# A change to a kernel

A Trainium2 kernel in raw Bass. Each change is traced through the code before it is run; then its result is given, and at the end why.

## The inputs

From the reference program:

~~~python
kernel_name = 'mk_seq_preln_d2_jaxref_r4_b30a8e'
~~~

The reference program's inputs, by name, type and shape:

~~~text
L0_attn_X: float32 [8, 512, 256]
L0_attn_W_Q: float32 [256, 256]
L0_attn_W_K: float32 [256, 256]
L0_attn_W_V: float32 [256, 256]
L0_ffn_Wr: float32 [8, 256]
L0_ffn_br: float32 [8]
L0_ffn_W1: float32 [8, 1024, 256]
L0_ffn_b1: float32 [8, 1024]
L0_ffn_W2: float32 [8, 256, 1024]
L0_ffn_b2: float32 [8, 256]
L1_attn_Wqkv: float32 [768, 256]
L1_attn_Wo: float32 [256, 256]
L1_ffn_wqkv: float32 [2, 256, 1536]
L1_ffn_q_scale: float32 [2, 64]
L1_ffn_k_scale: float32 [2, 64]
L1_ffn_wo: float32 [2, 512, 256]
L1_ffn_ln_g: float32 [2, 256]
L1_ffn_ln_b: float32 [2, 256]
L1_ffn_w1: float32 [2, 256, 1364]
L1_ffn_b1: float32 [2, 1364]
L1_ffn_w2: float32 [2, 682, 256]
L1_ffn_b2: float32 [2, 256]
~~~

## The kernel

This version passes the check below. Parts that the changes do not touch are left out, as marked.

~~~python
from contextlib import ExitStack
import numpy as np
import concourse.bass as bass
from concourse import mybir
F32 = mybir.dt.float32
F32R = mybir.dt.float32r
BF16 = mybir.dt.bfloat16
I32 = mybir.dt.int32
U32 = mybir.dt.uint32
ALU = mybir.AluOpType
ACT = mybir.ActivationFunctionType
AX = mybir.AxisListType.X
P = 128
B, L, D = 8, 512, 256
NT = L // P
DC = D // P
NS = 2
PAIRS = B // NS
TOK = B * L
TILES = TOK // P
EXPERTS, FF = 8, 1024
# ... lines 22 to 28 stand in the diff
    def __init__(self, eng, sem):
        self.eng, self.sem, self.n = eng, sem, 0
    def mark(self, ins):
        self.n += 1
        ins.then_inc(self.sem, 1)
        return self.n
    def step(self, ins):
        self.eng.wait_ge(self.sem, self.mark(ins))
    def wait(self, n):
        self.eng.wait_ge(self.sem, n)
def tile_stats(dve, chain, parts, stats, t):
    for i, src in enumerate(parts(t)):
        last = chain.mark(dve.bn_stats(stats[:, t, 6 * i:6 * i + 6], src))
    return last
def row_stats(dve, chain, var_ready, parts, stats, mv, ve, done=0):
    for t in range(done, NT):
        last = tile_stats(dve, chain, parts, stats, t)
# ... lines 46 to 48 left out
        last = chain.mark(dve.bn_aggr(mv[:, t, :], stats[:, t, 0:6 * n]))
    chain.wait(last)
    dve.tensor_scalar(ve[:, :], mv[:, :, 1], EPS, None, ALU.add).then_inc(var_ready, 1)
# ... lines 52 to 56 left out
def phase_attn0(nc, g):
    with ExitStack() as ctx:
        def sb(name, shape, dt=F32):
            return ctx.enter_context(nc.sbuf_tensor(f"a_{name}", shape, dt))
# ... lines 61 to 63 left out
        def sem(name):
            sems.append(ctx.enter_context(nc.semaphore(f"a_{name}", num=LOOP_SEMS + len(sems))))
            return sems[-1]
        def sem2(name):
            return [sem(f"{name}{s}") for s in range(NS)]
# ... lines 69 to 71 left out
        wr = sb("wr", [P, DC, EXPERTS])
        br = sb("br", [P, EXPERTS])
        xpos = sb("xpos", [P, 4, L])
        decay = sb("decay", [P, 7 * P])
        rows_of = [stream("rows", [P, NT, D]), stream("other_rows", [P, NT, D])]
        xn = stream("xn", [P, NT, D])
        xnT = stream("xnT", [P, DC, L])
        qT, kT = stream("qT", [P, DC, L]), stream("kT", [P, DC, L])
# ... lines 80 to 85 stand in the diff
        ve, rstd = stream("ve", [P, NT]), stream("rstd", [P, NT])
        nmax, rsum, rinv = stream("nmax", [P, NT]), stream("rsum", [P, NT]), stream("rinv", [P, NT])
        bank = [[ctx.enter_context(nc.psum_tensor(f"bank{s}{i}", [P, L], F32)) for i in range(4)]
# ... lines 89 to 94 stand in the diff
        xn_ready, xnT_psum, xnT_ready = sem2("xn_ready"), sem2("xnT_psum"), sem2("xnT_ready")
        qk_psum, qk_mults, qk_ready = sem2("qk_psum"), sem2("qk_mults"), sem2("qk_ready")
        v_psum, v_ready = sem2("v_psum"), sem2("v_ready")
        scores_ready, nmax_ready, probs_ready = sem2("scores_ready"), sem2("nmax_ready"), sem2("probs_ready")
# ... lines 99 to 106 left out
        with nc.Block() as block:
            @block.sync
            def _(sp):
                def load(pair):
                    for s in range(NS):
                        if pair >= 2:
                            sp.wait_ge(x_moved[s], 16 * (pair - 1))
                            sp.wait_ge(x2_ready[s], (pair - 1) * NT)
                        sp.dma_start(rows_of[pair % 2][s][:], g.X[pair * NS + s].rearrange("(t p) n -> p t n", p=P)).then_inc(x_in[s], 16)
                load(0)
                for pair in range(PAIRS):
                    sp.wait_ge(qk_psum[0], pair * 2 + 1)
                    if pair + 1 < PAIRS:
# ... lines 120 to 132 stand in the diff
                def first_stats(s, pair):
                    rows = rows_of[pair % 2][s]
                    dve.wait_ge(x_in[s], 16 * (pair + 1))
                    row_stats(dve, chain, var_ready[s], lambda t: [rows[:, t, :]], stats[s], mv[s], ve[s])
                def first_norm(s, pair):
                    rows = rows_of[pair % 2][s]
                    for ins in normalised_rows(dve, rstd_ready[s], pair + 1, lambda t: [rows[:, t, :]], mv[s], rstd[s],
# ... lines 140 to 146 left out
                for pair in range(PAIRS):
                    x = rows_of[pair % 2]
                    def rotate(s, i):
                        dve.wait_ge(qk_psum[s], pair * 2 + i + 1)
                        even, odd = bank[s][2 * i], bank[s][2 * i + 1]
# ... lines 152 to 157 stand in the diff
                        dve.wait_ge(scores_ready[s], pair * NT + qt + 1)
                        dve.tensor_reduce(nmax[s][:, qt:qt + 1], bank[s][qt % 2][:], AX, ALU.max, negate=True)\
                           .then_inc(nmax_ready[s], 1)
                    def decayed(s, qt):
# ... lines 162 to 164 left out
                        dve.tensor_tensor(probsT[s][:].rearrange("p a b -> p (a b)"), bank[s][2][:],
                                          decay[:, qt * P:qt * P + L], ALU.mult).then_inc(probsT_ready[s], 1)
                    def residual(s, qt):
                        chain.step(dve.reciprocal(rinv[s][:, qt:qt + 1], rsum[s][:, qt:qt + 1]))
                        dve.wait_ge(o_psum[s], pair * NT + qt + 1)
                        dve.scalar_tensor_tensor(x[s][:, qt, :], bank[s][3][:, 0:D], rinv[s][:, qt:qt + 1],
                                                 x[s][:, qt, :], ALU.mult, ALU.add).then_inc(x1_ready[s], 1)
                    def second_stats(s):
                        dve.wait_ge(x1_ready[s], pair * NT + NT)
# ... lines 174 to 180 stand in the diff
                            rotate(s, i)
                    for qt in range(NT + 1):
                        for s in range(NS):
                            if qt < NT:
# ... lines 185 to 189 left out
                                residual(s, qt - 1)
                        if pair + 1 < PAIRS and qt < NT:
                            if qt < NS:
                                first_stats(qt, pair + 1)
# ... lines 194 to 199 stand in the diff
                    for s in range(NS):
                        dve.wait_ge(logits_psum[s], pair + 1)
                        tile = (pair * NS + s) * NT
                        dve.tensor_tensor(g.logits[:, tile:tile + NT, :],
                                          bank[s][2][:, 0:NT * EXPERTS].rearrange("p (t e) -> p t e", e=EXPERTS),
                                          br[:].unsqueeze(1).to_broadcast([P, NT, EXPERTS]), ALU.add).then_inc(logits_read[s], 1)
            @block.gpsimd
            def _(pool):
# ... lines 208 to 213 left out
                pool.memset(g.minus_half[:], -0.5).then_inc(g.pool_consts, 1)
                pool.memset(g.zrow[:], 0.0).then_inc(g.pool_consts, 1)
                pool.wait_ge(g.pool_consts, 2)
                for s in range(NS):
                    first_power(s, 0)
                for pair in range(PAIRS):
                    for i, dst in enumerate([qT, kT]):
                        for s in range(NS):
                            for j, op in enumerate([ALU.subtract, ALU.add]):
                                pool.wait_ge(qk_mults[s], pair * 8 + 4 * i + 2 * j + 2)
                                pool.tensor_tensor(dst[s][:, j, :], prods[s][:, 2 * j, :], prods[s][:, 2 * j + 1, :], op)\
                                    .then_inc(qk_ready[s], 1)
# ... lines 226 to 231 left out
            def _(act):
# ... lines 233 to 240 left out
                for pair in range(PAIRS):
# ... lines 242 to 256 left out
                    for s in range(NS):
                        for c in range(DC):
                            act.wait_ge(x2T_psum[s], pair * DC + c + 1)
                            act.activation(x2T[s][:, c, :], bank[s][2 + c][:], ACT.Copy).then_inc(x2T_ready[s], 1)
            @block.tensor
            def _(pe):
# ... lines 263 to 272 left out
                for pair in range(PAIRS):
# ... lines 274 to 291 left out
                    def scores(s, qt):
                        if qt == 0:
                            pe.wait_ge(qk_ready[s], pair * 4 + 4)
# ... lines 295 to 316 left out
                        last.then_inc(o_psum[s], 1)
                    def second_transposes(s):
                        pe.wait_ge(x1_ready[s], pair * NT + NT)
                        for c in range(DC):
# ... lines 321 to 328 stand in the diff
                        for t in range(NT):
                            for c in range(DC):
                                last = pe.matmul(bank[s][2][:, t * EXPERTS:(t + 1) * EXPERTS], x2T[s][:, c, t * P:(t + 1) * P],
# ... lines 332 to 361 left out
        with nc.Block() as block:
            @block.sync
            def _(sp):
                for s in range(NS):
                    sp.wait_ge(x_moved[s], 16 * PAIRS)
class Shared:
    def __init__(self, nc, ctx):
        self.nc, self.ctx = nc, ctx
    def take(self, v):
        self.X, self.W_Q, self.W_K, self.W_V, self.WrT, self.br = v["X"], v["W_Q"], v["W_K"], v["W_V"], v["WrT"], v["br"]
        self.W1T, self.W2T, self.b1T, self.b2d = v["W1T"], v["W2T"], v["b1T"], v["b2d"]
# ... lines 373 to 375 left out
        self.xpos0, self.decay, self.ranks, self.iota = v["xpos0"], v["decay"], v["ranks"], v["iota"]
        self.rope1, self.rope2 = v["rope1"], v["rope2"]
        self.ident_d, self.shift_d, self.mask_d = v["ident_d"], v["shift_d"], v["mask_d"]
    def once(self, name):
        return self.ctx.enter_context(self.nc.semaphore(name))
    def keep(self, name, shape, dt=F32):
        return self.ctx.enter_context(self.nc.sbuf_tensor(name, shape, dt))
def phase_route(nc, g):
    TE = TILES * EXPERTS
# ... lines 385 to 428 stand in the diff
                step(dve.tensor_scalar(order[:], iota[:, 0:EXPERTS], -1.0, float(EXPERTS), ALU.mult, ALU.add))
# ... lines 430 to 467 stand in the diff
            return ctx.enter_context(nc.sbuf_tensor(f"m_{name}", shape, dt))
        sems = []
        def sem(name):
            sems.append(ctx.enter_context(nc.semaphore(f"m_{name}", num=LOOP_SEMS + len(sems))))
            return sems[-1]
        XB = 4
        xs = sb("xs", [P, XB, D])
        xsT = sb("xsT", [P, 2, DC, P])
# ... lines 476 to 484 stand in the diff
        x_in = [sem(f"xs_in{i}") for i in range(XB)]
        xT_psum, xT_ready, w1_staged = sem("xT_psum"), sem("xT_ready"), sem("w1_staged")
        h_psum, h_ready, y_psum, y_ready = sem("h_psum"), sem("h_ready"), sem("y_psum"), sem("y_ready")
        y_out = [sem(f"y_out{i}") for i in range(2)]
        sem_range = range(sems[0].num, sems[-1].num + 1)
        def owner_of(eng, j):
            return eng.value_load(g.owner[0:1, j:j + 1], min_val=0, max_val=EXPERTS - 1)
        with nc.Block() as block:
            @block.sync
            def _(sp):
                def store(j):
# ... lines 496 to 510 stand in the diff
                def stage_w1(j):
                    owner[j % 3] = owner_of(dve, j)
                    e = bass.ds(owner[j % 3], 1)
                    if j >= 2:
                        dve.wait_ge(h_ready, 2 * (j - 1))
                    dve.tensor_copy(w1s[j % 2].unsqueeze(1), g.w1[:, e]).then_inc(w1_staged, 1)
                    dve.tensor_copy(b1s[:, j % 2, :].unsqueeze(1), g.b1[:, e, :]).then_inc(w1_staged, 1)
                def finish(j):
                    dve.wait_ge(y_psum, j + 1)
                    if j >= 2:
                        dve.wait_ge(y_out[j % 2], 16 * (j // 2))
                    dve.tensor_tensor(y[:, j % 2, :].unsqueeze(1), y_bank[j % 2][:, 0:D].unsqueeze(1),
                                      g.b2[:, bass.ds(owner[j % 3], 1), :], ALU.add).then_inc(y_ready, 1)
                dve.wait_ge(g.w1_in, 16 * (EXPERTS + 1))
                dve.wait_ge(g.w2_in, 16 * (EXPERTS + 1))
                for j in range(2):
                    stage_w1(j)
                for j in range(SLOTS):
                    if j + 2 < SLOTS:
                        stage_w1(j + 2)
                    finish(j)
            @block.scalar
            def _(act):
                def xT_out(j):
                    act.wait_ge(xT_psum, j + 1)
                    if j >= 2:
                        act.wait_ge(h_psum, 2 * (j - 1))
                    act.activation(xsT[:, j % 2].rearrange("p c n -> p (c n)"), xT_bank[j % 2][:, 0:DC * P], ACT.Copy)\
                       .then_inc(xT_ready, 1)
                xT_out(0)
                for j in range(SLOTS):
                    if j + 1 < SLOTS:
                        xT_out(j + 1)
                    act.wait_ge(w1_staged, 2 * (j + 1))
                    if j >= 2:
                        act.wait_ge(y_psum, j - 1)
                    for h in range(2):
                        act.wait_ge(h_psum, 2 * j + h + 1)
                        for f in range(4):
                            last = act.activation(hT[:, j % 2, 4 * h + f, :], h_bank[2 * (j % 2) + h][:, f, :], ACT.Relu,
                                                  bias=b1s[:, j % 2, 4 * h + f:4 * h + f + 1])
                        last.then_inc(h_ready, 1)
            @block.tensor
            def _(pe):
                owner = [None] * 2
                def flip(j):
                    pe.wait_ge(x_in[j % XB], 16 * (j // XB + 1))
# ... lines 558 to 561 left out
                    last.then_inc(xT_psum, 1)
# ... lines 563 to 582 left out
                pe.wait_ge(g.w1_in, 16 * (EXPERTS + 1))
                pe.wait_ge(g.w2_in, 16 * (EXPERTS + 1))
# ... lines 585 to 596 left out
def phase_attn1(nc, g):
    with ExitStack() as ctx:
        def sb(name, shape, dt=F32):
            return ctx.enter_context(nc.sbuf_tensor(f"c_{name}", shape, dt))
# ... lines 601 to 603 left out
        def sem(name):
            sems.append(ctx.enter_context(nc.semaphore(f"c_{name}", num=LOOP_SEMS + len(sems))))
            return sems[-1]
        def sem2(name):
            return [sem(f"{name}{s}") for s in range(NS)]
# ... lines 609 to 635 left out
        bank = [[ctx.enter_context(nc.psum_tensor(f"cbank{s}{i}", [P, L], F32)) for i in range(4)]
                for s in range(NS)]
# ... lines 638 to 643 left out
        x_in, row_copied, y0_ready = sem2("cx_in"), sem2("row_copied"), sem2("y0_ready")
        var2_ready, rstd2_ready = sem2("cvar2"), sem2("crstd2")
        x2_ready, dve_chain, var_ready, rstd_ready = sem2("x2_ready"), sem("c_chain"), sem2("cvar"), sem2("crstd")
# ... lines 647 to 652 left out
        nmax_high, nmax_split, nmaxT_psum, nmaxT_ready = sem("nmax_high"), sem("nmax_split"), sem("nmaxT_psum"), sem("nmaxT_ready")
        nmax_rows = [sem2(f"nmax_rows{i}") for i in range(2)]
        turned_scores, banned_out, pv_done, o_ready = sem2("turned_scores"), sem2("banned_out"), sem("pv_done"), sem("o_ready")
        oT_psum, oT_ready, raw_ready, raw_psum = sem2("oT_psum"), sem2("oT_ready"), sem("raw_ready"), sem("raw_psum")
# ... lines 657 to 660 left out
        LAG = 3
# ... lines 662 to 680 left out
        def gather(pool, s, pair):
            for t in range(NT):
                pool.indirect_dma_start(rows_of[pair % 2][s][:, t, :], None, g.ys_d,
                                        bass.IndirectOffsetOnAxis(ap=rowb[s][:, t:t + 1], axis=0)).then_inc(y_in[s], 16)
        with nc.Block() as block:
            @block.sync
            def _(sp):
                for s in range(NS):
                    sp.dma_start(came[s][:], g.x1_d[s].rearrange("(t p) n -> p t n", p=P)).then_inc(first_in, 16)
                sp.dma_start(w[:], g.Wqkv1T.rearrange("(c p) n -> p c n", p=P)).then_inc(c_in, 16)
                sp.dma_start(rope[:], g.rope1).then_inc(c_in, 16)
                for s in range(NS):
                    sp.dma_start(wo[s][:], g.Wo1T[s].rearrange("(c p) n -> p c n", p=P)).then_inc(c_in, 16)
                sp.wait_ge(first_in, 16 * NS)
                sp.wait_ge(c_in, 64)
            @block.gpsimd
            def _(pool):
                for s in range(NS):
                    pool.tensor_copy(rowb[s][:], g.row_of[:, s * NT:(s + 1) * NT]).then_inc(row_first, 1)
                pool.wait_ge(row_first, NS)
                for s in range(NS):
                    gather(pool, s, 0)
            @block.vector
            def _(dve):
                dve.tensor_copy(identr[:], g.ident[:]).then_inc(c_set, 1)
                for s in range(NS):
                    dve.memset(v[s][:], 0.0).then_inc(c_set, 1)
                for s in range(NS):
                    dve.wait_ge(c_set, 1 + NS)
                    dve.memset(v[s][:, :, :, DH1:DH1 + 1], 1.0).then_inc(c_set, 1)
                for s in range(NS):
                    dve.memset(qhl[s][:, :, 2, :].bitcast(F32), 0.0).then_inc(c_set, 1)
                    dve.memset(khl[s][:, :, 2, 2:DH1].bitcast(F32), 0.0).then_inc(c_set, 1)
                    dve.memset(khl[s][:, :, 2, 0:2].bitcast(F32), 1.0).then_inc(c_set, 1)
                dve.memset(nmax_hl[:].bitcast(F32), 0.0).then_inc(c_set, 1)
                dve.wait_ge(c_set, 2 + 5 * NS)
        with nc.Block() as block:
            @block.sync
            def _(sp):
                for pair in range(PAIRS):
                    for s in range(NS):
                        if pair + 1 < PAIRS:
                            sp.wait_ge(xnT_psum[s], pair * DC + DC)
                            sp.dma_start(came[s][:], g.x1_d[pair * NS + (NS + s)].rearrange("(t p) n -> p t n", p=P)).then_inc(x_in[s], 16)
                    for c in range(CHUNKS):
                        sp.wait_ge(nmaxT_ready, pair * CHUNKS + c + 1)
                        for s in range(NS):
                            for i in range(2):
                                h, row = head(s, c, i), 2 * (2 * s + i)
                                r = 64 * (h % 2) + 2 * DH1
                                sp.dma_start(qT[s][r:r + 2, h // 2, :].bitcast(F32), nmaxT[row:row + 2, c % 2, :].bitcast(F32)).then_inc(nmax_rows[c % 2][s], 16)
                    for s in range(NS):
                        sp.wait_ge(x3_ready[s], pair * NT + NT)
                        sp.dma_start(g.x3_d[pair * NS + s].rearrange("(t p) n -> p t n", p=P), rows_of[pair % 2][s][:]).then_inc(x_stored[s], 16)
                    for s in range(NS):
                        sp.wait_ge(y0_ready[s], pair * NT + NT)
                        sp.dma_start(g.y_d[0][pair * NS + s].rearrange("(t p) n -> p t n", p=P), y0[s]).then_inc(y_stored[s], 16)
            @block.gpsimd
            def _(pool):
                for pair in range(PAIRS):
# ... lines 741 to 749 left out
                    def low_q(s, t):
                        pool.wait_ge(high_ready[s], pair * (2 * NT) + 2 * t + 1)
                        src, high = cosed[s][:, 0:D].rearrange("p (h d) -> p h d", d=DH1), qhl[s][:, :, 0, :]
                        pool.tensor_tensor(qhl[s][:, :, 1, :], src, high.bitcast(F32), ALU.subtract).then_inc(q_split[s], 1)
                    for t in range(NT):
                        for s in range(NS):
                            pool.wait_ge(turned[s], pair * (3 * NT) + 3 * (t + 1))
                            pool.tensor_tensor(cosed[s][:], cosed[s][:], sined[s][:], ALU.add).then_inc(rotated[s], 1)
# ... lines 758 to 760 left out
                    if pair + 1 < PAIRS:
                        for s in range(NS):
                            pool.wait_ge(y_in[s], (pair + 1) * (16 * NT))
                            first = (pair + 1) * (NS * NT) + s * NT
                            pool.tensor_copy(rowb[s][:], g.row_of[:, first:first + NT]).then_inc(row_copied[s], 1)
# ... lines 766 to 770 left out
                    def split_maxima(c):
# ... lines 772 to 779 left out
                        pool.tensor_tensor(low, src, high.bitcast(F32), ALU.subtract).then_inc(nmax_split, 1)
# ... lines 781 to 800 left out
            def _(dve):
                chain = Chain(dve, dve_chain)
                for pair in range(PAIRS):
                    x = rows_of[pair % 2]
                    def first_norm(trip):
                        rows = rows_of[trip % 2]
                        for s in range(NS):
                            if trip:
                                dve.wait_ge(x_in[s], trip * 16)
# ... lines 810 to 898 left out
            def _(act):
# ... lines 900 to 958 left out
            def _(pe):
# ... lines 960 to 1107 left out
        with nc.Block() as block:
            @block.sync
            def _(sp):
                for s in range(NS):
                    sp.wait_ge(x_stored[s], 16 * PAIRS)
                    sp.wait_ge(y_stored[s], 16 * PAIRS)
# ... lines 1114 to 1117 left out
UC = (HID + P - 1) // P
def phase_layers(nc, g):
    LAYERS = 2
    TRIPS = LAYERS * PAIRS
    with ExitStack() as ctx:
        def sb(name, shape, dt=F32):
            return ctx.enter_context(nc.sbuf_tensor(f"l_{name}", shape, dt))
        def stream(name, shape, dt=F32):
            return [sb(f"{name}{s}", shape, dt) for s in range(NS)]
        def paired(name, shape, other, other_shape):
            offset = -(-nc.sbuf_base // 32) * 32
            first = sb(name, shape)
# ... lines 1130 to 1134 left out
        def sem(name):
            sems.append(ctx.enter_context(nc.semaphore(f"l_{name}", num=LOOP_SEMS + len(sems))))
            return sems[-1]
# ... lines 1138 to 1144 left out
        w2_raw, w2 = weight("w2", [P, UC, D])
        wo = sb("wo", [P, HP2, D])
        b1 = sb("b1", [P, 2, UC])
        b2 = sb("b2", [P, D])
# ... lines 1149 to 1177 left out
        bank = [[turned_banks[:, s, :] if i == 2 else ctx.enter_context(nc.psum_tensor(f"l_bank{s}{i}", [P, L], F32)) for i in range(4)]
                for s in range(NS)]
# ... lines 1180 to 1196 left out
        w2_psum, y2_ready, x_in, xadded = sem2("w2_psum"), sem2("y2_ready"), sem2("x_in"), sem2("xadded")
# ... lines 1198 to 1208 left out
        LAG = 3
# ... lines 1210 to 1214 left out
        def rows(c):
# ... lines 1216 to 1242 left out
        with nc.Block() as block:
            @block.sync
            def _(sp):
                for dst, src in first_loads(0):
                    sp.dma_start(dst, src).then_inc(w_in, 16)
                for s in range(NS):
                    sp.dma_start(came[s][:], g.y_d[0][s].rearrange("(t p) n -> p t n", p=P)).then_inc(first_in, 16)
                for dst, src in split_loads(0) + late_loads(0):
                    sp.dma_start(dst, src).then_inc(late_in, 16)
                sp.wait_ge(first_in, 16 * NS)
            @block.vector
            def _(dve):
                for s in range(NS):
                    dve.memset(yT[s][:, 1, 0:1].bitcast(F32), 0.0)
                dve.wait_ge(w_in, FIRST_ALL)
                for k in range(TABLES):
                    table(dve, k).then_inc(w_set, 1)
                dve.wait_ge(w_high, 1)
                dve.tensor_tensor(wqkv[0][:], wqkv_raw[:], wqkv[1][:].bitcast(F32), ALU.subtract).then_inc(w_set, 1)
                dve.wait_ge(w_set, TABLES + 1)
            @block.scalar
            def _(act):
                act.wait_ge(w_in, FIRST_ALL)
                act.activation(wqkv[1][:], wqkv_raw[:], ACT.Copy).then_inc(w_high, 1)
        with nc.Block() as block:
# ... lines 1268 to 1273 left out
            def _(sp):
# ... lines 1275 to 1302 left out
            def _(pool):
                for pair in range(TRIPS):
                    layer, trip = divmod(pair, PAIRS)
                    def add(s, t, j):
# ... lines 1307 to 1360 left out
            def _(dve):
# ... lines 1362 to 1369 left out
                for pair in range(TRIPS):
# ... lines 1371 to 1490 left out
                    for i in range(len(chunks) + 1):
# ... lines 1492 to 1497 left out
                        if pair == PAIRS - 1 and 4 <= i < 4 + PIECES:
                            dve.wait_ge(w_high, i - 4 + 2)
                            dve.tensor_tensor(piece(wqkv[0], i - 4), piece(wqkv_raw, i - 4), piece(wqkv[1], i - 4).bitcast(F32), ALU.subtract).then_inc(w_low, 1)
                        if i == 1:
                            low_rows(1)
                    for s in range(NS):
                        for t in range(NT):
# ... lines 1505 to 1509 left out
                            dve.tensor_tensor(y[s][:, t, :], bank[s][t % 2][:, 0:D], y[s][:, t, :], ALU.add).then_inc(y2_ready[s], 1)
# ... lines 1511 to 1513 left out
            def _(act):
# ... lines 1515 to 1518 left out
                for pair in range(TRIPS):
# ... lines 1520 to 1539 left out
                    for i in range(len(turns) + LAG):
                        now = turns[i] if i < len(turns) else None
                        before = turns[i - LAG] if i >= LAG else None
# ... lines 1543 to 1620 left out
            def _(pe):
# ... lines 1622 to 1628 left out
                for pair in range(TRIPS):
# ... lines 1630 to 1692 left out
                    def output(u):
# ... lines 1694 to 1697 left out
                        cp, w, _ = units[0][u]
# ... lines 1699 to 1781 left out
        with nc.Block() as block:
            @block.sync
            def _(sp):
                for s in range(NS):
                    sp.wait_ge(stored[s], 16 * TRIPS)
def shape_tables():
    f = np.float32
    t = {}
    scale_vec = ((np.arange(0, D, 2, dtype=f) + f(0.4 * D)) / f(1.4 * D)).astype(f)
    scale = (scale_vec[None, :] ** (np.arange(L, dtype=f) / f(512.0))[:, None]).astype(f)
    inv_freq = (f(1.0) / f(10000.0) ** (np.arange(D // 2, dtype=f) / f(D // 2))).astype(f)
    angle = (np.arange(L, dtype=f)[:, None] * inv_freq[None, :]).astype(f)
    sin, cos = np.sin(angle), np.cos(angle)
    inv = (f(1.0) / scale).astype(f)
    t["xpos0"] = np.stack([(cos * scale).T, (sin * scale).T, (cos * inv).T, (sin * inv).T], axis=1)
# ... lines 1797 to 1803 stand in the diff
    sign = np.where(np.arange(dh) % 2 == 0, f(-1), f(1)).astype(f)
    rope = np.stack([np.cos(ang), np.sin(ang) * sign], axis=1)
    rope = rope.astype(f)
    rope = np.stack([rope * f(0.25), rope], axis=1)
    t["rope1"] = rope.reshape(NT, P, 2, 2, dh).transpose(1, 0, 2, 3, 4)
    dh, window = 64, 128
    half = np.arange(0, dh, 2, dtype=f)
    invf = (f(1.0) / f(10000.0) ** (half / f(dh))).astype(f)
    fr = (np.arange(L, dtype=f)[:, None] * invf[None, :]).astype(f)
    fr = np.concatenate([fr, fr], axis=-1)
    base = ((half + f(0.4 * dh)) / f(1.4 * dh)).astype(f)
    power = ((np.arange(L, dtype=f) - f(L // 2)) / f(window // 2)).astype(f)
# ... lines 1816 to 1825 left out
    a, cc = np.arange(P)[:, None], np.arange(P)[None, :]
    ban = np.stack([a > cc, cc > a], axis=1) * -1e30
    masks = np.concatenate([np.eye(P)[:, None, :], ban], axis=1)
    t["mask"] = np.concatenate([masks, np.roll(masks, P // 2, axis=0)], axis=1).astype(f)
    return {k: np.ascontiguousarray(v) for k, v in t.items()}
def head_rows():
    order = [[4 * (c // 2) + (c % 2 ^ s) + 2 * i for c in range(H1 // 2) for i in range(2)] for s in range(NS)]
    return np.array(order)[:, :, None] * DH1 + np.arange(DH1)
def build(nc, g):
# ... lines 1835 to 1848 stand in the diff
                for dst, src in [(g.ident, g.ident_d), (g.shift, g.shift_d), (mask_f32, g.mask_d)]:
                    sp.dma_start(dst[:], src).then_inc(tables_in, 16)
            @block.vector
            def _(dve):
                dve.wait_ge(tables_in, 48)
                dve.tensor_copy(g.mask[:], mask_f32[:]).then_inc(tables_in, 1)
                dve.wait_ge(tables_in, 49)
        with ExitStack() as experts:
# ... lines 1857 to 1868 stand in the diff
        phase_layers(nc, g)
def kernel(**inputs):
    import concourse.bacc as bacc
    from concourse.bass_utils import run_bass_kernel_spmd
    a = {k: np.asarray(v) for k, v in inputs.items()}
    tables = shape_tables()
    HIDDEN = a["L1_ffn_b1"].shape[1] // 2
    padded = np.zeros((B + NS, L, D), a["L0_attn_X"].dtype)
    padded[0:B] = a["L0_attn_X"]
    b1 = np.zeros((2, UC * P, 2), np.float32)
    b1[:, 0:HIDDEN] = a["L1_ffn_b1"].reshape(2, 2, HIDDEN).transpose(0, 2, 1)
# ... lines 1880 to 1906 left out
~~~

## The check

Each version is built for the chip and then run in the instruction-level simulator with its race detector on. The run must end, and the outputs must be finite and agree with the reference within bounds. A version can fail by a data race, a semaphore race, a deadlock, NaN or inf, wrong values, a read of memory that it has not written, or a refusal by the build. The simulator fills memory that was never written with NaN and refuses most reads of bytes that still belong to an earlier tile.

## Change 1, to the kernel above

~~~diff
--- before.py
+++ after.py
@@ -22,7 +22,7 @@
 FC = FF // P
 SLOTS = TILES + EXPERTS - 1
 MAXSLOT = SLOTS + 1
-ZEROED = 5
+EARLY_W2 = PAIRS
 EPS = 1e-5
 LOOP_SEMS = 150
 class Chain:
@@ -80,6 +80,7 @@
         x2T = qT
         v = stream("v", [P, NT, D])
         prods = stream("prods", [P, 4, L])
+        x2n = [a[:, 0:2, :].rearrange("p a (b n) -> p (a b) n", n=D) for a in prods]
         probs = stream("probs", [P, L])
         probsT = stream("probsT", [P, NT, P])
         stats, mv = stream("stats", [P, NT, 6]), stream("mv", [P, NT, 2])
@@ -89,6 +90,7 @@
                 for s in range(NS)]
         consts_in = g.once("consts_in")
         x_moved = [g.once(f"x_moved{s}") for s in range(NS)]
+        x2_stored = g.x2_stored
         x_in = [g.once(f"x_in{s}") for s in range(NS)]
         dve_chain, var_ready, rstd_ready = sem("dve_chain"), sem2("var_ready"), sem2("rstd_ready")
         var2_ready, rstd2_ready, x2_ready, x2T_psum, x2T_ready = (sem2(n) for n in ("var2_ready", "rstd2_ready", "x2_ready", "x2T_psum", "x2T_ready"))
@@ -120,13 +122,19 @@
                         load(pair + 1)
                     for i in range(NS):
                         sp.dma_start(g.w1[:, pair * NS + i], g.W1T[pair * NS + i].rearrange("(c p) f -> p c f", p=P)).then_inc(g.w1_in, 16)
-                    sp.wait_ge(g.pool_consts, 2)
-                    for i in range(MAXSLOT // PAIRS // ZEROED):
-                        first = pair * (MAXSLOT // PAIRS * P) + i * ZEROED * P
-                        sp.dma_start(g.xs_d[first:first + ZEROED * P, :].rearrange("(p a) n -> p (a n)", p=P), g.zrow[:]).then_inc(g.zeros_out, 16)
+                    sp.dma_start(g.w2_early[:, pair], g.W2T[pair].rearrange("(c p) n -> p c n", p=P)).then_inc(g.w2_in, 16)
+                    if pair == 0:
+                        sp.dma_start(g.ranks_sb[:], g.ranks).then_inc(g.tables_in, 16)
+                        sp.dma_start(g.iota_sb[:], g.iota).then_inc(g.tables_in, 16)
+                        sp.wait_ge(g.pool_consts, 2)
+                        sp.dma_start(g.xn2_d[0:1, :], g.zrow[:]).then_inc(g.zeros_out, 16)
                     for s in range(NS):
                         sp.wait_ge(x1_ready[s], pair * NT + NT)
                         sp.dma_start(g.x1_d[pair * NS + s].rearrange("(t p) n -> p t n", p=P), rows_of[pair % 2][s][:]).then_inc(x_moved[s], 16)
+                    for s in range(NS):
+                        first = (pair * NS + s) * L + 1
+                        sp.wait_ge(x2_ready[s], pair * NT + NT)
+                        sp.dma_start(g.xn2_d[first:first + L, :].rearrange("(t p) n -> p t n", p=P), x2n[s]).then_inc(x2_stored[s], 16)
             @block.vector
             def _(dve):
                 chain = Chain(dve, dve_chain)
@@ -152,6 +160,9 @@
                         cos, sin = xpos[:, 2 * i, :], xpos[:, 2 * i + 1, :]
                         if i == 1:
                             dve.wait_ge(qk_ready[s], pair * 4 + 2)
+                        elif pair:
+                            dve.wait_ge(x2T_psum[s], pair * DC)
+                            dve.wait_ge(x2_stored[s], 16 * pair)
                         for j, (a, b) in enumerate([(even, cos), (odd, sin), (odd, cos), (even, sin)]):
                             dve.tensor_tensor(prods[s][:, j, :], a[:], b, ALU.mult).then_inc(qk_mults[s], 1)
                     def row_max(s, qt):
@@ -174,7 +185,7 @@
                         row_stats(dve, chain, var2_ready[s], lambda t: [x[s][:, t, :]], stats[s], mv[s], ve[s])
                     def second_norm(s):
                         for ins in normalised_rows(dve, rstd2_ready[s], pair + 1, lambda t: [x[s][:, t, :]], mv[s], rstd[s],
-                                                   lambda t: [g.xn2[:, (pair * NS + s) * NT + t, :]]):
+                                                   lambda t: [x2n[s][:, t, :]]):
                             ins.then_inc(x2_ready[s], 1)
                     for i in range(2):
                         for s in range(NS):
@@ -194,6 +205,7 @@
                             else:
                                 first_norm(qt - NS, pair + 1)
                     for s in range(NS):
+                        dve.wait_ge(qk_ready[s], pair * 4 + 4)
                         second_stats(s)
                     for s in range(NS):
                         second_norm(s)
@@ -321,8 +333,7 @@
                             for t in range(NT):
                                 if c == 0:
                                     pe.wait_ge(x2_ready[s], pair * NT + t + 1)
-                                tile = (pair * NS + s) * NT + t
-                                last = pe.transpose(bank[s][2 + c][:, t * P:(t + 1) * P], g.xn2[:, tile, c * P:(c + 1) * P], g.ident[:])
+                                last = pe.transpose(bank[s][2 + c][:, t * P:(t + 1) * P], x2n[s][:, t, c * P:(c + 1) * P], g.ident[:])
                             last.then_inc(x2T_psum[s], 1)
                     def route(s):
                         pe.wait_ge(x2T_ready[s], pair * DC + DC)
@@ -385,44 +396,57 @@
     with ExitStack() as ctx:
         def sb(name, shape, dt=F32):
             return ctx.enter_context(nc.sbuf_tensor(f"m_{name}", shape, dt))
-        ranks, iota = sb("ranks", [P, 2 * P]), sb("iota", [P, P])
+        ranks, iota = g.ranks_sb, g.iota_sb
         best, score = sb("best", [P, TILES]), sb("score", [P, TILES, EXPERTS])
         onehot = sb("onehot", [P, TILES, EXPERTS])
         order = sb("order", [P, EXPERTS])
         totals, upto = sb("totals", [P, EXPERTS, TILES]), sb("upto", [P, EXPERTS, TILES])
-        ones, starts = sb("ones", [P, TILES]), sb("starts", [P, TILES])
-        passed = sb("passed", [P, EXPERTS, TILES])
+        ones, starts, slot_starts = sb("ones", [P, TILES]), sb("starts", [P, TILES]), sb("slot_starts", [P, SLOTS])
+        passed, before = sb("passed", [P, EXPERTS, TILES]), sb("before", [P, EXPERTS, TILES])
         slots_of, ends, base = sb("slots_of", [P, EXPERTS]), sb("ends", [P, EXPERTS]), sb("base", [P, EXPERTS])
         over, owner = sb("over", [P, MAXSLOT, EXPERTS]), sb("owner", [P, MAXSLOT])
         rows, row = sb("rows", [P, TILES, EXPERTS]), sb("row", [P, TILES])
+        within_bits = sb("within_bits", [P, TILES], I32)
+        within, start = sb("within", [P, TILES]), sb("start", [P, TILES])
+        place_in = sb("place_in", [P, TILES, P], BF16)
+        slot_in = sb("slot_in", [P, TILES, SLOTS], BF16)
+        numbers = sb("numbers", [P, TILES, 2, SLOTS], BF16)
         rank_psum = ctx.enter_context(nc.psum_tensor("rank_psum", [P, TE], F32))
         total_psum = ctx.enter_context(nc.psum_tensor("total_psum", [P, TE], F32))
-        tables_in, dve_chain = g.once("tables_in"), g.once("rt_chain")
+        number_psum = ctx.enter_context(nc.psum_tensor("number_psum", [P, 2, SLOTS], F32))
+        tile_part = sb("tile_part", [P, SLOTS])
+        dve_chain = g.once("rt_chain")
         onehot_ready, counted = g.once("onehot_ready"), g.once("counted")
-        rows_ready, scattered = g.once("rows_ready"), g.once("scattered")
+        slots_found, places_found, numbered = g.once("slots_found"), g.once("places_found"), g.once("numbered")
+        GROUP = 4
         with nc.Block() as block:
             @block.sync
             def _(sp):
-                sp.dma_start(ranks[:], g.ranks).then_inc(tables_in, 16)
-                sp.dma_start(iota[:], g.iota).then_inc(tables_in, 16)
+                for e in range(EARLY_W2, EXPERTS):
+                    sp.dma_start(g.w2[:, e], g.W2T[e].rearrange("(c p) n -> p c n", p=P)).then_inc(g.w2_in, 16)
                 sp.dma_start(g.b1[:], g.b1T).then_inc(g.w1_in, 16)
-                for e in range(EXPERTS):
-                    sp.dma_start(g.w2[:, e], g.W2T[e].rearrange("(c p) n -> p c n", p=P)).then_inc(g.w2_in, 16)
                 sp.dma_start(g.b2[:], g.b2d.partition_broadcast(P)).then_inc(g.w2_in, 16)
             @block.tensor
             def _(pe):
-                pe.wait_ge(tables_in, 32)
+                pe.wait_ge(g.tables_in, 32)
                 pe.wait_ge(onehot_ready, 1)
                 oh = onehot[:].rearrange("p t e -> p (t e)")
                 pe.matmul(rank_psum[:], ranks[:, 0:P], oh, start=True, stop=True)
                 pe.matmul(total_psum[:], ranks[:, P:2 * P], oh, start=True, stop=True).then_inc(counted, 1)
+                pe.wait_ge(slots_found, 2)
+                for t in range(TILES):
+                    if t % GROUP == 0:
+                        pe.wait_ge(places_found, t // GROUP + 1)
+                    last = pe.matmul(number_psum[:].rearrange("p a j -> p (a j)"), place_in[:, t, :], numbers[:, t].rearrange("p a j -> p (a j)"),
+                                     start=t == 0, stop=t == TILES - 1)
+                last.then_inc(numbered, 1)
             @block.vector
             def _(dve):
                 chain = Chain(dve, dve_chain)
                 step = chain.step
                 def over_experts(a):
                     return a.unsqueeze(2).to_broadcast([P, a.shape[1], EXPERTS])
-                dve.wait_ge(tables_in, 32)
+                dve.wait_ge(g.tables_in, 32)
                 step(dve.memset(ones[:], 1.0))
                 step(dve.tensor_reduce(best[:], g.logits[:], AX, ALU.max))
                 step(dve.tensor_tensor(onehot[:], g.logits[:], over_experts(best[:]), ALU.is_equal))
@@ -430,38 +454,46 @@
                 step(dve.tensor_tensor(score[:], onehot[:], order[:].unsqueeze(1).to_broadcast([P, TILES, EXPERTS]), ALU.mult))
                 step(dve.tensor_reduce(best[:], score[:], AX, ALU.max))
                 dve.tensor_tensor(onehot[:], score[:], over_experts(best[:]), ALU.is_equal).then_inc(onehot_ready, 1)
+                step(dve.tensor_scalar(starts[:], iota[:, 0:TILES], float(P), None, ALU.mult))
+                step(dve.tensor_scalar(slot_starts[:], iota[:, 0:SLOTS], float(P), None, ALU.mult))
                 dve.wait_ge(counted, 1)
                 step(dve.tensor_copy(totals[:], total_psum[:].rearrange("p (t e) -> p e t", e=EXPERTS)))
                 for e in range(EXPERTS):
                     last = chain.mark(dve.tensor_tensor_scan(upto[:, e, :], ones[:], totals[:, e, :], 0.0, ALU.mult, ALU.add))
                 chain.wait(last)
-                step(dve.tensor_scalar(starts[:], iota[:, 0:TILES], float(P), None, ALU.mult))
                 step(dve.tensor_tensor(passed[:], upto[:, :, TILES - 1:TILES].to_broadcast([P, EXPERTS, TILES]),
                                        starts[:].unsqueeze(1).to_broadcast([P, EXPERTS, TILES]), ALU.is_gt))
                 step(dve.tensor_reduce(slots_of[:], passed[:], AX, ALU.add))
                 step(dve.tensor_tensor_scan(ends[:], ones[:, 0:EXPERTS], slots_of[:], 0.0, ALU.mult, ALU.add))
                 step(dve.tensor_tensor(base[:], ends[:], slots_of[:], ALU.subtract))
                 step(dve.tensor_scalar(base[:], base[:], float(P), None, ALU.mult))
+                step(dve.tensor_tensor(before[:], upto[:], totals[:], ALU.subtract))
+                step(dve.tensor_tensor(rows[:], rank_psum[:].rearrange("p (t e) -> p t e", e=EXPERTS),
+                                       before[:].rearrange("p e t -> p t e"), ALU.add))
+                step(dve.tensor_tensor(rows[:], rows[:], base[:].unsqueeze(1).to_broadcast([P, TILES, EXPERTS]), ALU.add))
+                step(dve.tensor_tensor(rows[:], rows[:], onehot[:], ALU.mult))
+                step(dve.tensor_reduce(row[:], rows[:], AX, ALU.add))
+                dve.memset(g.row_of[:, TILES:TILES + NS * NT], 0)
+                step(dve.tensor_copy(g.row_of[:, 0:TILES], row[:]))
+                step(dve.tensor_scalar(within_bits[:], g.row_of[:, 0:TILES], P - 1, None, ALU.bitwise_and))
+                step(dve.tensor_copy(within[:], within_bits[:]))
+                step(dve.tensor_tensor(start[:], row[:], within[:], ALU.subtract))
+                step(dve.tensor_tensor(slot_in[:], start[:].unsqueeze(2).to_broadcast([P, TILES, SLOTS]),
+                                       slot_starts[:].unsqueeze(1).to_broadcast([P, TILES, SLOTS]), ALU.is_equal))
+                dve.tensor_tensor(numbers[:, :, 0, :], slot_in[:], iota[:, 0:TILES].unsqueeze(2).to_broadcast([P, TILES, SLOTS]),
+                                  ALU.mult).then_inc(slots_found, 1)
+                dve.tensor_scalar(numbers[:, :, 1, :], slot_in[:], iota[:, P:P + 1], None, ALU.mult).then_inc(slots_found, 1)
+                for k in range(TILES // GROUP):
+                    tiles = slice(k * GROUP, (k + 1) * GROUP)
+                    dve.tensor_tensor(place_in[:, tiles, :], within[:, tiles].unsqueeze(2).to_broadcast([P, GROUP, P]),
+                                      iota[:, 0:P].unsqueeze(1).to_broadcast([P, GROUP, P]), ALU.is_equal).then_inc(places_found, 1)
                 step(dve.tensor_tensor(over[:], ends[:].unsqueeze(1).to_broadcast([P, MAXSLOT, EXPERTS]),
                                        iota[:, 0:MAXSLOT].unsqueeze(2).to_broadcast([P, MAXSLOT, EXPERTS]), ALU.is_le))
                 step(dve.tensor_reduce(owner[:], over[:], AX, ALU.add))
                 step(dve.tensor_scalar(g.owner[:], owner[:], float(EXPERTS - 1), None, ALU.min))
-                step(dve.tensor_tensor(passed[:], upto[:], totals[:], ALU.subtract))
-                step(dve.tensor_tensor(rows[:], rank_psum[:].rearrange("p (t e) -> p t e", e=EXPERTS),
-                                       passed[:].rearrange("p e t -> p t e"), ALU.add))
-                step(dve.tensor_tensor(rows[:], rows[:], base[:].unsqueeze(1).to_broadcast([P, TILES, EXPERTS]), ALU.add))
-                step(dve.tensor_tensor(rows[:], rows[:], onehot[:], ALU.mult))
-                step(dve.tensor_reduce(row[:], rows[:], AX, ALU.add))
-                dve.memset(g.row_of[:, TILES:TILES + NS * NT], 0)
-                dve.tensor_copy(g.row_of[:, 0:TILES], row[:]).then_inc(rows_ready, 1)
-            @block.gpsimd
-            def _(pool):
-                pool.wait_ge(rows_ready, 1)
-                pool.wait_ge(g.zeros_out, 16 * (MAXSLOT // ZEROED))
-                for t in range(TILES):
-                    pool.indirect_dma_start(g.xs_d, bass.IndirectOffsetOnAxis(ap=g.row_of[:, t:t + 1], axis=0),
-                                            g.xn2[:, t, :], None).then_inc(scattered, 16)
-                pool.wait_ge(scattered, 16 * TILES)
+                dve.wait_ge(numbered, 1)
+                step(dve.tensor_scalar(tile_part[:], number_psum[:, 0, :], float(P), None, ALU.mult))
+                step(dve.tensor_tensor(g.source[:], number_psum[:, 1, :], tile_part[:], ALU.add))
 def phase_experts(nc, g):
     with ExitStack() as ctx:
         def sb(name, shape, dt=F32):
@@ -476,9 +508,7 @@
         hT = sb("hT", [P, 2, FC, P])
         y = sb("y", [P, 2, D])
         b1s = sb("b1s", [P, 2, FC])
-        W = DC * FF
-        staged = g.xn2[:].rearrange("p t n -> p (t n)")
-        w1s = [staged[:, k * W:(k + 1) * W].rearrange("p (c f) -> p c f", c=DC) for k in range(2)]
+        w1s = [sb(f"w1s{k}", [P, DC, FF])[:] for k in range(2)]
         xT_bank = [ctx.enter_context(nc.psum_tensor(f"xT_bank{i}", [P, 512], F32)) for i in range(2)]
         h_bank = [ctx.enter_context(nc.psum_tensor(f"h_bank{i}", [P, 4, P], F32)) for i in range(4)]
         y_bank = [ctx.enter_context(nc.psum_tensor(f"y_bank{i}", [P, 512], F32)) for i in range(2)]
@@ -496,15 +526,19 @@
                     sp.wait_ge(y_ready, j + 1)
                     sp.dma_start(g.ys_d[j * P:(j + 1) * P, :], y[:, j % 2, :]).then_inc(y_out[j % 2], 16)
                 for j in range(SLOTS):
-                    if j >= XB:
-                        sp.wait_ge(xT_psum, j - XB + 1)
-                    sp.dma_start(xs[:, j % XB, :], g.xs_d[j * P:(j + 1) * P, :]).then_inc(x_in[j % XB], 16)
-                    if j >= XB:
-                        store(j - XB)
-                for j in range(SLOTS - XB, SLOTS):
                     store(j)
                 for k in range(2):
                     sp.wait_ge(y_out[k], 16 * ((SLOTS - k + 1) // 2))
+            @block.gpsimd
+            def _(pool):
+                pool.wait_ge(g.zeros_out, 16)
+                for s in range(NS):
+                    pool.wait_ge(g.x2_stored[s], 16 * PAIRS)
+                for j in range(SLOTS):
+                    if j >= XB:
+                        pool.wait_ge(xT_psum, j - XB + 1)
+                    pool.indirect_dma_start(xs[:, j % XB, :], None, g.xn2_d,
+                                            bass.IndirectOffsetOnAxis(ap=g.source[:, j:j + 1], axis=0)).then_inc(x_in[j % XB], 16)
             @block.vector
             def _(dve):
                 owner = [None] * 3
@@ -1797,7 +1831,7 @@
     t["decay"] = f(0.9) ** np.abs(np.arange(7 * P)[None, :] - (NT - 1) * P - np.arange(P)[:, None]).astype(f)
     t["ident"] = np.eye(P, dtype=f)
     t["ranks"] = np.concatenate([np.triu(np.ones((P, P), f), 1), np.ones((P, P), f)], axis=1)
-    t["iota"] = np.tile(np.arange(P, dtype=f)[None, :], (P, 1))
+    t["iota"] = np.concatenate([np.tile(np.arange(P, dtype=f)[None, :], (P, 1)), np.arange(1, P + 1, dtype=f)[:, None]], axis=1)
     dh = 16
     freqs = np.exp(f(-np.log(10000.0)) * np.arange(0, dh, 2, dtype=f) / f(dh)).astype(f)
     ang = np.repeat(np.arange(L, dtype=f)[:, None] * freqs[None, :], 2, axis=1).astype(f)
@@ -1835,14 +1869,15 @@
     with g.ctx:
         g.ident, g.shift = g.keep("ident", [P, P]), g.keep("shift", [P, 2, P])
         g.mask, g.minus_half = g.keep("mask", [P, 6, P], BF16), g.keep("minus_half", [P, 2 * H2])
-        g.row_of, g.owner = g.keep("row_of", [P, TILES + NS * NT], I32), g.keep("owner", [P, MAXSLOT], I32)
+        g.row_of = g.keep("row_of", [P, TILES + NS * NT], I32)
         g.x1_d = nc.dram_tensor("x1_d", (B + NS, L, D), F32).ap()
         g.x3_d = nc.dram_tensor("x3_d", (B, L, D), F32).ap()
         g.y_d = [nc.dram_tensor(f"y{i}_d", (B + NS, L, D), F32).ap() for i in range(2)]
-        g.xs_d = nc.dram_tensor("xs_d", (MAXSLOT * P, D), F32).ap()
+        g.xn2_d = nc.dram_tensor("xn2_d", (TOK + 1, D), F32).ap()
         g.ys_d = nc.dram_tensor("ys_d", (SLOTS * P, D), F32).ap()
         tables_in = g.once("kept_in")
-        g.w1_in, g.w2_in, g.pool_consts, g.zeros_out = (g.once(n) for n in ("w1_in", "w2_in", "pool_consts", "zeros_out"))
+        g.w1_in, g.w2_in, g.pool_consts, g.zeros_out, g.tables_in = (g.once(n) for n in ("w1_in", "w2_in", "pool_consts", "zeros_out", "tables_in"))
+        g.x2_stored = [g.once(f"x2_stored{s}") for s in range(NS)]
         with nc.sbuf_tensor("mask_f32", [P, 6, P], F32) as mask_f32, nc.Block() as block:
             @block.sync
             def _(sp):
@@ -1857,12 +1892,17 @@
             def sb(name, shape, dt=F32):
                 return experts.enter_context(nc.sbuf_tensor(name, shape, dt))
             g.w1 = sb("w1", [P, EXPERTS, DC, FF])
-            g.xn2 = sb("xn2", [P, TILES, D])
             g.logits = sb("logits", [P, TILES, EXPERTS])
-            with nc.sbuf_tensor("zrow", [P, ZEROED * D], F32) as zrow:
+            g.owner, g.source = sb("owner", [P, MAXSLOT], I32), sb("source", [P, SLOTS], I32)
+            g.ranks_sb, g.iota_sb = sb("ranks_sb", [P, 2 * P]), sb("iota_sb", [P, P + 1])
+            offset = -(-nc.sbuf_base // 32) * 32
+            g.w2_early = sb("w2_early", [P, EARLY_W2, FC, D])
+            with nc.sbuf_tensor("zrow", [1, D], F32) as zrow:
                 g.zrow = zrow
                 phase_attn0(nc, g)
-            g.w2, g.b1, g.b2 = sb("w2", [P, EXPERTS, FC, D]), sb("b1", [P, EXPERTS, FC]), sb("b2", [P, EXPERTS, D])
+            sb("w2_rest", [P, EXPERTS - EARLY_W2, FC, D])
+            g.w2 = nc.alloc_sbuf_tensor_at("w2", [P, EXPERTS, FC, D], F32, offset=offset)
+            g.b1, g.b2 = sb("b1", [P, EXPERTS, FC]), sb("b2", [P, EXPERTS, D])
             phase_route(nc, g)
             phase_experts(nc, g)
         phase_attn1(nc, g)
~~~

### Trace

1. Hunks in order.
- Constants: `ZEROED` goes, `EARLY_W2 = PAIRS` = 4.
- attn0 buffers: `x2n`, a view of the first half of `prods`; semaphores `x2_stored`.
- attn0 sync: zero stores go; w2 loads, `ranks`/`iota` loads, one zero row and stores of `x2n` to `xn2_d` come in.
- attn0 vector: waits in `rotate`, `second_norm` writes `x2n`, a wait before `second_stats`.
- attn0 tensor: transposes read `x2n`.
- route: tables preloaded, scatter replaced by matmuls into `number_psum`, giving `g.source`.
- experts: own `w1s`; gpsimd gathers rows of `xn2_d`.
- tables: `iota` gains column 128 holding p+1.
- build: `xn2_d`, `g.owner`, `g.source`, `w2_early`, the aliased `w2`, a smaller `zrow`.

2. Shape of `x2n`. `a[:, 0:2, :]` is [128, 2, 512] with steps 512 and 1; split by n=256 and merged, it is [128, 4, 256] with step 256. The merge is regular, so the view is legal.

3. Does `second_norm` overwrite products that Pool still reads? Pool increments `qk_ready[s]` four times a pair after reading all products. `dve.wait_ge(qk_ready[s], pair * 4 + 4)` stands before `second_stats` for both streams, hence before any `second_norm`. Pair 0 waits 4, pair 3 waits 16; both are reached by then, since `scores` needed the same count.

4. Does the next `rotate` overwrite `x2n` while PE or the store reads it? For pair 1, i=0, it waits `x2T_psum[s]` ≥ 2 and `x2_stored[s]` ≥ 16; pair 3 waits 6 and 48. PE increments `x2T_psum` once per c after four transposes, so both halves are covered. One store per stream per pair exists, and store p+1 cannot issue before `rotate` has seen store p, so one semaphore never covers two stores in flight.

5. Can these waits close a cycle? SP at the end of pair p waits `x2_ready[s]` ≥ 4p+4, which DVE gives before its logits wait. SP then waits for `qk_psum[0]` of p+1, and `load(p+2)` needs `x_moved` and `x2_ready` of pairs already done. From SP, DVE in `rotate(p+1)` needs only the store SP has already been free to issue. At pair 0 SP also waits `pool_consts` ≥ 2, which Pool gives at its start. No cycle appears.

6. SP tables. `tables_in` gets 16+16 and both readers wait 32. `w1_in` gets 8 experts plus b1 = 144. `w2_in` gets four early, four in route, and b2 = 9×16 = 144, matching `16 * (EXPERTS + 1)`.

7. The w2 alias. `offset` is the 32-aligned base; `w2_early` is 4·8·256·4 = 32768 bytes. After `zrow` leaves, `w2_rest` starts where `zrow` stood, directly behind. `g.w2` at `offset` spans both, so `g.w2[:, e]` for e<4 reads what `w2_early[:, pair]` loaded. `paired` computes a base the same way.

8. Space. `xn2` (32768) is replaced by `w2_early` (32768); `zrow` drops from 5120 to 1024; tables, owner and source add about 1.9 KiB. The attn0 peak shrinks. Experts lose 32768 and gain 16384 for `w1s`.

9. Does the w2 load of expert 4 overwrite `zrow` while its store reads it? No `zeros_out` wait comes first. The zero store precedes every `x1_d` store on SP, and attn0 ends on `x_moved` ≥ 64. The Trainium skill's DMA page says a semaphore increment is strongly ordered behind earlier writes of the same SDMA engine. The x1 store has 128 partitions, so it uses all 16 engines; its full count covers the zero store.

10. The last `x2n` store is issued after that. Is `prods` reused before `x2_stored` is awaited? Counting from `zrow`'s start: 1024, three weights of 2048 (their lines are left out; D×D sizes assumed), 96, 8192, 3584, rows 16384, xn 8192, xnT 8192, q/k 16384, v 8192: `prods` starts near 76384. Route reaches 32768+256+8192+about 25632 = 66848. Experts reach 41216+4096+2048+8192+2048+64+16384 = 74048. Neither touches `prods`, by a margin of about 2.3 KB in experts. Pool awaits `x2_stored` ≥ 64 before the gathers, so attn1 is safely later.

11. Route arithmetic. `row` = rank + before + base, below 39·128 = 4992. `within_bits` = row & 127, on int32; the skill's DVE operand page says bitwise work passes raw bits exactly, with a raw immediate. It rests on the builder encoding 127 as an integer for an int32 operand; nothing printed contradicts that. `start` = row − within equals one of `slot_starts`. `numbers` holds tile ≤ 31 and p+1 ≤ 128, both exact in bf16. For tile t, out[i, j] sums `place_in[p,t,i]`·`numbers[p,t,·,j]`; each row (j, i) belongs to at most one token, so `source` = 128·tile + p + 1, or 0 if empty. Token n was stored at row n+1: `first = (pair*NS+s)*L + 1`. Row 0 is zeros. Maximum 4096 fits `TOK + 1` rows.

12. Matmul group. 78 columns, `start` at t=0 and `stop` at 31. Could another `start` clear it? `rank_psum` and `total_psum` matmuls come earlier in PE order, and MATMULs complete in order. DVE's reads of those precede `slots_found`, so even a shared bank would not collide. DVE reads `number_psum` after `numbered`.

13. DVE order in route. Every dependent op follows a `step`; `places_found` goes 1..8 and PE waits t//4+1. `slots_found` ≥ 2 covers both halves of `numbers`. The final two ops are stepped; one PSUM input each. The iota scalar column is fp32 [P,1], legal. `before` replaces the second use of `passed`, and `starts` is only computed earlier, after the `tables_in` wait.

14. Experts. Pool waits `zeros_out` ≥ 16 and both `x2_stored` ≥ 64, then gathers; j=0..3 free, j=4 waits `xT_psum` ≥ 1, j=38 waits 35. PE's `flip` reads slot j%4 after `x_in` ≥ 16·(j//4+1), with one gather in flight per semaphore. SP stores alone on `y_ready`; slots come from `y_out`. The removed zero fill and scatter have no reader left: `xs_d` is gone from the printed code.

15. Left-out lines include the declaration of the `iota` input, whose shape must follow the table; the verdict does not rest on guessing it.

16. Weighing: no fault followed through. The riskiest new access is the reuse of `prods` as `x2n`, closed by `dve.wait_ge(x2_stored[s], 16 * pair)` with `qk_ready` before it, and after attn0 by the addresses in step 10. What remains is the int immediate and that undrained store. The forecast is a pass.

Verdict before the run: it passes the check (chance of passing: 83 in 100).

### Result

The version read memory that it had not written, or went out of bounds.

~~~text
RuntimeError: Attempt to read data for sbuf tensor w2_2051 (id: 62) accessed memory that's potentially conflicting with
  - w2_early (line 1893, 
~~~

## Trying a fix

The message refuses a read of SBUF tensor `w2_2051` (id 62) because its bytes conflict with `w2_early`; the 1893 belongs to `w2_early`, and the list is cut there. In attn0, `sp.dma_start(g.w2_early[:, pair], ...)` writes experts 0 to 3 under that name. After attn0, `alloc_sbuf_tensor_at("w2", ...)` puts another tensor at the same `offset`, and only experts 4 to 7 are written through it. A read of an early expert through `g.w2` therefore meets bytes that belong to `w2_early`. Step 7 checked the addresses, not the ownership. The loads need the name of the reader. Two separate tensors would not serve a run-time expert index, so `g.w2` is placed before attn0, and `w2_early` and `w2_rest` only reserve its space.

~~~diff
--- before.py
+++ after.py
@@ -123,5 +123,5 @@
                     for i in range(NS):
                         sp.dma_start(g.w1[:, pair * NS + i], g.W1T[pair * NS + i].rearrange("(c p) f -> p c f", p=P)).then_inc(g.w1_in, 16)
-                    sp.dma_start(g.w2_early[:, pair], g.W2T[pair].rearrange("(c p) n -> p c n", p=P)).then_inc(g.w2_in, 16)
+                    sp.dma_start(g.w2[:, pair], g.W2T[pair].rearrange("(c p) n -> p c n", p=P)).then_inc(g.w2_in, 16)
                     if pair == 0:
                         sp.dma_start(g.ranks_sb[:], g.ranks).then_inc(g.tables_in, 16)
@@ -1897,10 +1897,10 @@
             g.ranks_sb, g.iota_sb = sb("ranks_sb", [P, 2 * P]), sb("iota_sb", [P, P + 1])
             offset = -(-nc.sbuf_base // 32) * 32
-            g.w2_early = sb("w2_early", [P, EARLY_W2, FC, D])
+            sb("w2_early", [P, EARLY_W2, FC, D])
+            g.w2 = nc.alloc_sbuf_tensor_at("w2", [P, EXPERTS, FC, D], F32, offset=offset)
             with nc.sbuf_tensor("zrow", [1, D], F32) as zrow:
                 g.zrow = zrow
                 phase_attn0(nc, g)
             sb("w2_rest", [P, EXPERTS - EARLY_W2, FC, D])
-            g.w2 = nc.alloc_sbuf_tensor_at("w2", [P, EXPERTS, FC, D], F32, offset=offset)
             g.b1, g.b2 = sb("b1", [P, EXPERTS, FC]), sb("b2", [P, EXPERTS, D])
             phase_route(nc, g)
~~~

All eight experts are now written and read through `w2`, so no early byte belongs to `w2_early`. The upper 32768 bytes still hold attn0 tensors until route loads experts 4 to 7 over them. The risk is that the placed allocation moves the SBUF base or objects to attn0 tensors above it, which would end in a space refusal. The undrained `zrow` store and a later hidden fault weigh less. A pass is likely. Chance of passing: 80 in 100.

The patched version stopped with an error in the simulator.

~~~text
RuntimeError: Attempt to update semaphore #150 c_cx_in0 but it's being used by a software dma
~~~

### A second try, on top of the first

The first fault is gone: the reads of `w2` no longer stop the run, which now reaches `phase_attn1`, where a second fault shows. The message refuses an update of semaphore #150, `c_cx_in0`, because a software DMA uses it. Each phase numbers its `sem(...)` from `LOOP_SEMS` = 150. In experts the first is `xs_in0`, so it too is #150. The change moved the loads of `xs` from `sp.dma_start` to `pool.indirect_dma_start`, which makes `x_in` semaphores of software DMAs; attn1 then reuses #150 for an SP load of `came`. #151 to #153 carry the same slip. The four need numbers that no later phase reuses. `g.once` gives them, as it did for the old scatter's `scattered`; renumbering only `cx_in` would leave the others exposed.

~~~diff
--- before.py
+++ after.py
@@ -513,5 +513,5 @@
         h_bank = [ctx.enter_context(nc.psum_tensor(f"h_bank{i}", [P, 4, P], F32)) for i in range(4)]
         y_bank = [ctx.enter_context(nc.psum_tensor(f"y_bank{i}", [P, 512], F32)) for i in range(2)]
-        x_in = [sem(f"xs_in{i}") for i in range(XB)]
+        x_in = [g.once(f"xs_in{i}") for i in range(XB)]
         xT_psum, xT_ready, w1_staged = sem("xT_psum"), sem("xT_ready"), sem("w1_staged")
         h_psum, h_ready, y_psum, y_ready = sem("h_psum"), sem("h_ready"), sem("y_psum"), sem("y_ready")
~~~

The gathers now signal four semaphores that stay allocated and keep their numbers, so attn1 can update #150 to #153. Counts and waits are unchanged: each starts at 0 and gains 16 per gather. `sems[0]` becomes `xT_psum`, so `sem_range` still covers every remaining experts semaphore. The new risks are four more permanent semaphores and a left-out line that likely clears `sem_range`; a later fault in the aliased buffers could also still show. A pass is likely. Chance of passing: 84 in 100.

The patched version passed the check.

The run confirms both repairs together; only the first had been run alone, and the patched version was not run on a chip. The first moves the same bytes and only quiets the check; the second gives the gathers semaphores of their own, at the price of four numbers held to the end. Whether a chip would meet the second fault is not shown. "Each phase numbers its `sem(...)`" is too wide: `phase_route` uses `g.once`. That early experts are read by a run-time index rests on left-out lines.

## Why change 1 failed

The first rule comes from the check: most reads of bytes that still belong to another tensor are refused, whatever their value. Before the change route loaded all eight experts through `g.w2`, so writer and reader shared one name. By the code the data was sound even in the failing version: the addresses are meant to coincide, and `pe.wait_ge(g.w2_in, 16 * (EXPERTS + 1))` waits for all nine loads. The objection was to ownership rather than to lost data (chip: not run).

The second rule comes from the second run: the simulator refuses an update from another use, here attn1's `cx_in`, of a semaphore number that a software DMA uses. The Trainium skill's DMA page calls a DMA issued from GpSimd software-generated and says to dedicate one semaphore to a DMA. Before the change SP loaded `xs`, so no software DMA touched the numbers from `LOOP_SEMS` there, and the scatter's `scattered` came from `g.once`. The change replaced the engine of those loads and left the `sem(...)` line of `x_in` as it was.

The trace in hindsight. Step 7 reached the exact place and closed it wrongly: "`g.w2[:, e]` for e<4 reads what `w2_early[:, pair]` loaded. `paired` computes a base the same way." It checked only that the addresses match. The likeness to `paired` compared base arithmetic alone, not which name does the writing and reading.

Step 14 recounted the gathers, "with one gather in flight per semaphore", and the counts hold. It named Pool as the issuer, but did not ask what that means for the semaphore, nor which phase uses the same number next. Both `x_in` of the experts and `cx_in` of attn1 are printed as `sem(...)` or `sem2(...)` on numbers from `LOOP_SEMS`.

Step 16 then ranked the `prods` view as the riskiest access. `x2n` is a view of the same tensor, so the name does not change there; the alias made by `alloc_sbuf_tensor_at` was the riskier one. The counts in steps 6 and 10 recompute.

To carry over. When a change lays a second tensor over bytes with `alloc_sbuf_tensor_at`, check that every byte read through the new name was written through that name; matching addresses and a complete semaphore wait do not satisfy this checker. When a load moves to GpSimd's queue, check also that its semaphore's number is not then updated by something other than a software DMA, such as an SP load in a later phase.
